# A change to a kernel

A Trainium2 kernel in raw Bass. Each change is traced through the code before it is run; then its result is given, and at the end why.

## The kernel

This version passes the check below. Parts that the changes do not touch are left out, as marked.

~~~python
import concourse.bass as bass
from concourse import mybir
from contextlib import ExitStack
def xattn_block_kernel(nc, x, ctx_in, wq, wk, wv, wo, w1, w2, columns, rows, out):
    f32, f16, i32 = mybir.dt.float32, mybir.dt.float16, mybir.dt.int32
    ALU, ACT, AX = mybir.AluOpType, mybir.ActivationFunctionType, mybir.AxisListType
    NBATCH, SQ, E = x.shape
    SK = ctx_in.shape[1]
    F = w1.shape[1]
    H = 16
    HD = E // H
    P = 128
    KT = E // P
    MT = F // P
    PAIRS = NBATCH // 2
    TOK = 2 * SQ
    TT = TOK // P
    NTOK = NBATCH * SQ
    CTOK = NBATCH * SK
    CSTART = [0, 128, 256, 384, CTOK - P]
    CTT = len(CSTART)
    CCH = CTOK // 2
    SK2 = 2 * SK
    NG = H // 2
    FILLS = [(0, 1, 2), (3, 4, 5), (6, 7)]
    NF = len(FILLS) * TT
    EPS = 1e-5
# ... lines 28 to 33 stand in the diff
        pos = slot // 2
        return 2 * ((pos % 2) * 4 + pos // 2) + slot % 2
    x_t = x.rearrange("b s e -> (b s) e").rearrange("(t p) e -> p t e", p=P)
    out_t = out.rearrange("b s e -> (b s) e").rearrange("(t p) e -> p t e", p=P)
    ctx_rows = ctx_in.rearrange("b s e -> (b s) e")
    stack = ExitStack()
    with stack:
        def sb(name, shape, dt):
            return stack.enter_context(nc.sbuf_tensor(name, shape, dt))
        def sem(name):
            return stack.enter_context(nc.semaphore(name))
        x_sb = sb("x_sb", [P, NTOK // P, E], f32)
        shared = sb("shared", [P, H * TOK], f32)
        shared_g = sb("shared_g", [P, MT * TOK], f32)
# ... lines 48 to 52 left out
        c_sb = in_shared(f32, CTT * E, "p (t e) -> p t e", e=E)
        wraw = {n: in_shared(f32, KT * E, "p (c n) -> p c n", n=E) for n in ("q", "k", "v")}
        wraw["o"] = sb("raw_o", [P, KT, E], f32)
        wraw["1"] = shared_g[:, 0:KT * F].rearrange("p (c n) -> p c n", n=F)
        wraw["2"] = shared_g[:, KT * F:KT * F + MT * E].rearrange("p (c n) -> p c n", n=E)
        wp = {n: sb(f"parts_{n}", [P, 2] + list(wraw[n].shape[1:]), f16) for n in wraw}
        cols = sb("cols", [P, 6 * KT + MT], f32)
        lng = {1: cols[:, 0:KT], 2: cols[:, 2 * KT:3 * KT]}
        lnb = {1: cols[:, KT:2 * KT], 2: cols[:, 3 * KT:4 * KT]}
        bcol = {"q": cols[:, 4 * KT:5 * KT], "k": cols[:, 5 * KT:6 * KT], "1": cols[:, 6 * KT:6 * KT + MT]}
        brows = sb("brows", [P, 3, E], f32)
        brow = {n: brows[:, j, :] for j, n in enumerate(("v", "o", "2"))}
        lnb1_rep = in_shared(f32, KT * P, "p (c n) -> p c n", n=P)
        bfull = {n: sb(f"bfull_{n}", [P, MT if n == "1" else KT], f32) for n in bcol}
        bscaled = {n: sb(f"bscaled_{n}", [P, KT], f32) for n in ("q", "k")}
        bv_full = sb("bv_full", [P, E], f32)
        bv_scaled = sb("bv_scaled", [P, E], f32)
# ... lines 70 to 74 left out
        scale_up = sb("scale_up", [P, 6], f32)
# ... lines 76 to 80 left out
        COL = {"q": 0, "k": 1, "v": 2, "1": 3, "o": 4, "2": 5}
# ... lines 82 to 87 left out
        c_hat = in_shared(f32, CTT * E, "p (t e) -> p t e", e=E)
        c_parts = in_shared(f16, CTT * E, "p (a t e) -> p a t e", a=2, e=E)
# ... lines 90 to 94 left out
        v_all = sb("v_all", [SK, NBATCH, E], f32)
        k_cur = sb("k_cur", [P, H, SK2], f16)
        v_cur = sb("v_cur", [SK, 2, H, 32], f32)
        x_hat = sb("x_hat", [P, TT, E], f32)
        x_parts = sb("x_parts", [P, 2, TT, E], f16)
# ... lines 100 to 109 left out
        o_nat = sb("o_nat", [P, TT, E], f32)
        o_parts = sb("o_parts", [P, 2, TT, E], f16)
        onT = sb("onT", [P, 2, KT, TOK], f16)
        x_res = sb("x_res", [P, TT, E], f32)
        x1 = sb("x1", [P, TT, E], f32)
        x1_res = sb("x1_res", [P, TT, E], f32)
        y_hat = sb("y_hat", [P, TT, E], f32)
        y_parts = sb("y_parts", [P, 2, TT, E], f16)
        yT = sb("yT", [P, 2, KT, TOK], f16)
        g_full = sb("g_full", [P, 2, TOK], f32)
        g_parts = shared_g[:, :].bitcast(f16).rearrange("p (a m n) -> p a m n", a=2, m=MT)
        g_hi, g_lo = g_parts[:, 0], g_parts[:, 1]
# ... lines 122 to 128 stand in the diff
        def half16(b):
            return bank[:, b, :].bitcast(f16)
        def transposed(half, first=4):
            return half16(first + half).rearrange("p (a k n) -> p a k n", a=2, k=KT)
        ld_c = [sem(f"ld_c{i}") for i in range(2)]
        ld_x = [sem(f"ld_x{i}") for i in range(PAIRS)]
        ld_w = {n: sem(f"ld_w{n}") for n in wraw}
        ld_cols, ld_rows = sem("ld_cols"), sem("ld_rows")
        pool_const = sem("pool_const")
        consts_ready = sem("consts_ready")
        lnb_rep_ready = sem("lnb_rep_ready")
        ln_step = {n: sem(f"ln_step_{n}") for n in ("c", "1", "rest", "2")}
        hat_ready = {n: sem(f"hat_ready_{n}") for n in ("c", "1", "2")}
        hi_ready = {n: sem(f"hi_ready_{n}") for n in ("c", "1", "2", "o")}
        rest_ready = sem("rest_ready")
# ... lines 144 to 146 left out
        bias_mm = {"a": sem("bias_mm_a"), "b": sem("bias_mm_b")}
        gained = {"a": sem("gained_a_ready"), "b": sem("gained_b_ready")}
# ... lines 149 to 151 left out
        scales_ready = {"a": sem("scales_ready_a"), "b": sem("scales_ready_b")}
        whi_ready = {n: sem(f"whi_{n}") for n in wraw}
        wlo_ready = {n: sem(f"wlo_{n}") for n in wraw}
        k_mm, khi_ready, klo_ready = sem("k_mm"), sem("khi_ready"), sem("klo_ready")
# ... lines 156 to 179 left out
        def _(sp):
            for i, (lo, hi) in enumerate(((0, 4), (4, 5))):
# ... lines 182 to 184 left out
            for n, w in (("k", wk), ("v", wv), ("q", wq)):
                sp.dma_start(wraw[n][:, :, :], w.rearrange("(c p) n -> p c n", p=P)).then_inc(ld_w[n], 16)
            sp.dma_start(x_sb[:, 0:TT, :], x_t[:, 0:TT, :]).then_inc(ld_x[0], 16)
            sp.dma_start(wraw["1"][:, :, :], w1.rearrange("(c p) n -> p c n", p=P)).then_inc(ld_w["1"], 16)
            for hh in range(2):
                for c1 in range(2):
                    src = wo.rearrange("(c k h r) n -> c h r k n", c=2, k=2, h=2)[c1, hh]
                    at = hh * 64 + c1 * 32
                    sp.dma_start(wraw["o"][at:at + 32, :, :], src).then_inc(ld_w["o"], 16)
            sp.dma_start(wraw["2"][:, :, :], w2.rearrange("(c p) n -> p c n", p=P)).then_inc(ld_w["2"], 16)
            for i in range(1, PAIRS):
                sp.dma_start(x_sb[:, i * TT:(i + 1) * TT, :], x_t[:, i * TT:(i + 1) * TT, :]).then_inc(ld_x[i], 16)
# ... lines 197 to 210 left out
            def store(f, t0, t1):
                for t in range(t0, t1):
                    sp.wait_ge(out_ready, f * TT + t + 1)
                    sp.dma_start(out_t[:, bass.ds(f * TT + t, 1), :], x1_res[:, t:t + 1, :]).then_inc(out_stored, 16)
            pack_q(0)
            pack_q(1)
            with sp.Fori(0, PAIRS - 2) as i:
# ... lines 218 to 220 left out
            store(PAIRS - 2, 0, TT)
            store(PAIRS - 1, 0, TT)
            sp.wait_ge(out_stored, 16 * TT * PAIRS)
        @block.gpsimd
        def _(pool):
            made = [0]
            def const_step(ins):
                made[0] += 1
                ins.then_inc(pool_const, 1)
# ... lines 230 to 240 left out
            for first in (0, 16):
                const_step(pool.affine_select(out=selector[96:128, :], in_=selector[96:128, :],
                                              compare_op=ALU.not_equal, fill=SEL, base=-first,
# ... lines 244 to 247 left out
            def share_magnitudes(g):
                pool.wait_ge(amax_ready[g], 6 if g == "a" else 4)
                pool.partition_all_reduce(amax_all[g][:, :], amax[g][:, :], P,
                                          bass.bass_isa.ReduceOp.max).then_inc(amax_shared[g], 1)
                pool.wait_ge(amax_shared[g], 1)
            def copy_v(a):
                wait(pool, pv_done, a * 4)
                pool.tensor_copy(v_cur[:, :, :, 0:HD],
                                 v_all[:, bass.ds(2 * a, 2), :].rearrange("p b (h d) -> p b h d", h=H))\
# ... lines 257 to 260 left out
                pool.tensor_tensor(x_res[:, :, :], x_sb[:, bass.ds(a * TT, TT), :],
                                   brow["o"][:, None, :].broadcast_to([P, TT, E]), ALU.add).then_inc(xres_ready, 1)
                pool.wait_ge(xres_ready, a + 1)
            def x1_with_bias(a):
                pool.wait_ge(x1_ready, a * TT + TT)
                wait(pool, out_stored, a * TT * 16)
                pool.tensor_tensor(x1_res[:, :, :], x1[:, :, :],
                                   brow["2"][:, None, :].broadcast_to([P, TT, E]), ALU.add).then_inc(x1res_ready, 1)
                pool.wait_ge(x1res_ready, a + 1)
            def normalise_x(a):
# ... lines 271 to 281 stand in the diff
                pool.tensor_tensor(x_parts[:, 0], x_hat[:, :, :], zero[:, :, None].broadcast_to([P, TT, E]), ALU.add)\
                    .then_inc(hi_ready["1"], 1)
                pool.wait_ge(hi_ready["1"], a + 1)
                pool.tensor_tensor(x_parts[:, 1], x_hat[:, :, :], x_parts[:, 0], ALU.subtract)\
                    .then_inc(lo_ready["1"], 1)
                pool.wait_ge(lo_ready["1"], a + 1)
            share_magnitudes("a")
            share_magnitudes("b")
            for b in range(NBATCH // 2):
                pool.wait_ge(v_copied, b + 1)
                pool.tensor_tensor(v_all[:, 2 * b:2 * b + 2, :], v_all[:, 2 * b:2 * b + 2, :],
                                   bv_scaled[0:SK, None, :].broadcast_to([SK, 2, E]), ALU.add).then_inc(v_ready, 1)
                pool.wait_ge(v_ready, b + 1)
            pool.wait_ge(ld_rows, 16)
            for i in range(PAIRS):
                pool.wait_ge(ld_x[i], 16)
# ... lines 298 to 302 left out
            with pool.Fori(0, PAIRS - 3) as i:
# ... lines 304 to 306 left out
            x1_with_bias(PAIRS - 2)
            x1_with_bias(PAIRS - 1)
        @block.scalar
        def _(act):
            def hi_part(n, a, src, dst):
                act.wait_ge(hat_ready[n], a + 1)
                act.activation(dst[:, 0], src[:, :, :], ACT.Copy).then_inc(hi_ready[n], 1)
            act.dma_start(cols[:, :], columns).then_inc(ld_cols, 16)
            act.dma_start(brows[:, :, :], rows.partition_broadcast(P)).then_inc(ld_rows, 16)
            act.wait_ge(pool_const, CONSTS)
            act.activation(k_cur[96:128, :, :], selector[96:128, :, None].broadcast_to([32, H, SK2]),
                           ACT.Copy).then_inc(consts_ready, 1)
            hi_part("c", 0, c_hat, c_parts)
            def context_hi(t):
                act.wait_ge(cT_done, t + 1)
                act.activation(cT[:, 0, :, t * P:CSTART[t] + P],
# ... lines 323 to 340 stand in the diff
                    act.activation(k_hi[:, h, c * CCH:(c + 1) * CCH], bank[:, K_BANKS[2 * h + c], 0:CCH], ACT.Identity,
# ... lines 342 to 356 stand in the diff
                    b0 = 2 * (s % 2)
                    act.activation(probs[:, 2 * s:2 * s + 2, :], bank[0:SK, b0:b0 + 2, :], ACT.Exp,
                                   scale=sc_exp[0:SK, :]).then_inc(exp_done, 1)
            def copy_o(a, g):
                act.wait_ge(pv_done, 4 * a + g + 1)
                act.activation(oT[:, g, :], bank[:, 4 + g % 2, :], ACT.Copy).then_inc(oT_ready, 1)
            def back(a):
                for t in range(TT):
                    act.wait_ge(onat_ready, TT * a + t + 1)
                    act.activation(o_parts[:, 0, t, :], o_nat[:, t, :], ACT.Copy).then_inc(hi_ready["o"], 1)
                act.wait_ge(onT_done, 2 * a + 1)
                act.activation(onT[:, :, :, 0:SQ], transposed(0), ACT.Copy).then_inc(onT_first, 1)
            def split_y(a):
                for t in range(TT):
                    act.wait_ge(hat_ready["2"], TT * a + t + 1)
                    act.activation(y_parts[:, 0, t, :], y_hat[:, t, :], ACT.Copy).then_inc(hi_ready["2"], 1)
            def copy_yT(f):
                act.wait_ge(yT_done, 2 * f + 1)
                act.activation(yT[:, :, :, 0:SQ], transposed(0), ACT.Copy).then_inc(yT_first, 1)
            def gelus(f, m0, m1):
                for m in range(m0, m1):
                    act.wait_ge(f1_done, f * MT + m + 1)
                    if m >= 2:
                        act.wait_ge(glo_ready, f * MT + m - 1)
                    act.activation(g_full[:, m % 2, :], bank[:, 6 + m % 2, :], ACT.Gelu,
                                   bias=bfull["1"][:, m:m + 1], scale=scale_dn[:, 3:4]).then_inc(gelu_done, 1)
                    act.wait_ge(gelu_done, f * MT + m + 1)
                    act.activation(g_hi[:, m, :], g_full[:, m % 2, :], ACT.Copy, scale=scale_up[:, 3:4])\
                        .then_inc(ghi_ready, 1)
            def pair(a, mlp=True, nxt=True):
                if mlp:
                    gelus(a - 1, 0, MT)
                first = 2 if mlp else 5
                exps(a, 0, first)
                if nxt:
                    queries_hi(a + 1, 0)
                exps(a, first, first + 1)
                if nxt:
                    queries_hi(a + 1, 1)
                exps(a, first + 1, 6)
                copy_o(a, 0)
                exps(a, 6, 8)
                for g in range(1, 4):
                    copy_o(a, g)
                back(a)
                split_y(a)
# ... lines 403 to 416 stand in the diff
                pair(i + 1)
            pair(PAIRS - 1, nxt=False)
            gelus(PAIRS - 1, 0, MT)
        @block.vector
        def _(dve):
            def row_stats(n, t, src):
                dve.bn_stats(ln_buf[n]["st"][:, t, :], src).then_inc(ln_step[n], 1)
            def inv_std(n, a, tiles, between=None):
                b = ln_buf[n]
                steps = tiles + 10 + 3 * NEWTON
                at = a * steps
                k = tiles
                between = dict(between or {})
                def results(more):
                    nonlocal k
                    if k - tiles in between:
                        between.pop(k - tiles)()
                    dve.wait_ge(ln_step[n], at + k)
                    k += more
                def vec(x):
                    return b[x][:, :]
                results(3)
                mean_e, mean_o = b["st"][:, :, 1], b["st"][:, :, 4]
                dve.tensor_tensor(vec("b"), mean_e, mean_o, ALU.subtract).then_inc(ln_step[n], 1)
                dve.tensor_tensor(vec("c"), b["st"][:, :, 2], b["st"][:, :, 5], ALU.add).then_inc(ln_step[n], 1)
                dve.tensor_tensor(vec("a"), mean_e, mean_o, ALU.add).then_inc(ln_step[n], 1)
                results(3)
                dve.tensor_tensor(vec("h"), vec("b"), vec("b"), ALU.mult).then_inc(ln_step[n], 1)
                dve.tensor_scalar(vec("y"), vec("c"), 1.0 / E, EPS, ALU.mult, ALU.add).then_inc(ln_step[n], 1)
                dve.tensor_scalar(vec("mean"), vec("a"), 0.5, None, ALU.mult).then_inc(ln_step[n], 1)
                results(1)
                dve.scalar_tensor_tensor(vec("v"), vec("h"), 0.25, vec("y"), ALU.mult, ALU.add)\
                    .then_inc(ln_step[n], 1)
                results(2)
                dve.tensor_scalar(vec("h").bitcast(i32), vec("v").bitcast(i32), 1, None,
                                  ALU.logical_shift_right).then_inc(ln_step[n], 1)
                dve.tensor_scalar(vec("c"), vec("v"), -0.5, None, ALU.mult).then_inc(ln_step[n], 1)
                results(1)
                dve.tensor_scalar(vec("y").bitcast(i32), vec("h").bitcast(i32), -1.0, RSQRT_SEED,
                                  ALU.mult, ALU.add).then_inc(ln_step[n], 1)
                for _ in range(NEWTON):
                    results(1)
                    dve.tensor_tensor(vec("a"), vec("y"), vec("y"), ALU.mult).then_inc(ln_step[n], 1)
                    results(1)
                    dve.tensor_tensor(vec("b"), vec("a"), vec("c"), ALU.mult).then_inc(ln_step[n], 1)
                    results(1)
                    dve.scalar_tensor_tensor(vec("y"), vec("b"), 1.5, vec("y"), ALU.add, ALU.mult)\
                        .then_inc(ln_step[n], 1)
                results(0)
                assert k == steps and not between, (k, steps, between)
            def normalised(n, t, src, hat):
                b = ln_buf[n]
                return dve.tensor_scalar(hat[:, t, :], src, b["mean"][:, t:t + 1], b["y"][:, t:t + 1],
                                         ALU.subtract, ALU.mult)
            def all_normalised(n, src, tiles, hat):
                for t in range(tiles):
                    ins = normalised(n, t, src(t), hat)
                ins.then_inc(hat_ready[n], 1)
            def lo_part(n, a, src, dst):
                dve.wait_ge(hi_ready[n], a + 1)
                dve.tensor_tensor(dst[:, 1], src[:, :, :], dst[:, 0], ALU.subtract).then_inc(lo_ready[n], 1)
            def gain(n, products):
                dve.wait_ge(bias_mm["a"], products)
                for c in range(KT):
                    dve.tensor_scalar(wraw[n][:, c, :], wraw[n][:, c, :], lng[1][:, c:c + 1], None, ALU.mult)\
                        .then_inc(gained["a"], 1)
            def magnitude(col, group, src, axis):
                dve.tensor_reduce(amax[group][:, col:col + 1], src, axis, ALU.max, apply_absolute_value=True)\
                    .then_inc(amax_ready[group], 1)
            def scales(group, lo, hi, pairs):
# ... lines 487 to 501 left out
                dve.tensor_scalar(scale_dn[:, lo:hi], inv[:, lo:hi], 1.0 / 16, None, ALU.mult).then_inc(s, 1)
                dve.wait_ge(s, k + 3)
                dve.reciprocal(scale_up[:, lo:hi], scale_dn[:, lo:hi]).then_inc(s, 1)
                dve.wait_ge(s, k + 4)
            def weight_lo(n, src):
                dve.wait_ge(whi_ready[n], 1)
                dve.scalar_tensor_tensor(wp[n][:, 1].rearrange("p c n -> p (c n)"),
                                         src.rearrange("p c n -> p (c n)"), scale_up[:, COL[n]:COL[n] + 1],
                                         wp[n][:, 0].rearrange("p c n -> p (c n)"),
                                         ALU.mult, ALU.subtract).then_inc(wlo_ready[n], 1)
            dve.wait_ge(ld_cols, 16)
            dve.tensor_copy(lnb1_rep[:, :, :], lnb[1][:, :, None].broadcast_to([P, KT, P])).then_inc(lnb_rep_ready, 1)
            dve.wait_ge(ld_c[0], 16)
            dve.wait_ge(ld_c[1], 16)
            for t in range(CTT):
                row_stats("c", t, c_sb[:, t, :])
            inv_std("c", 0, CTT, {14: lambda: gain("k", 1)})
            all_normalised("c", lambda t: c_sb[:, t, :], CTT, c_hat)
            gain("v", 2)
            gain("q", 3)
            dve.wait_ge(gained["a"], 3 * KT)
            for n in ("k", "v", "q"):
                magnitude(COL[n], "a", wraw[n][:, :, :], AX.XY)
            dve.tensor_tensor(bfull["q"][:, :], bank[:, 6, 0:KT], bcol["q"][:, :], ALU.add).then_inc(consts_ready, 1)
            dve.tensor_tensor(bfull["k"][:, :], bank[:, 6, KT:2 * KT], bcol["k"][:, :], ALU.add)\
                .then_inc(consts_ready, 1)
            dve.wait_ge(ld_rows, 16)
            dve.tensor_tensor(bv_full[:, :], bank[:, 5, 0:E], brow["v"][:, :], ALU.add).then_inc(consts_ready, 1)
            dve.wait_ge(consts_ready, 4)
            magnitude(3, "a", bfull["q"][:, :], AX.X)
            magnitude(4, "a", bfull["k"][:, :], AX.X)
            magnitude(5, "a", bv_full[:, :], AX.X)
            dve.wait_ge(pool_const, CONSTS)
            for u in range(2):
                dve.tensor_reduce(evenodd[:, u:u + 1], blocks[:, u:8:2], AX.X, ALU.add).then_inc(consts_ready, 1)
            def scales_a():
                scales("a", 0, 3, None)
                for n in ("q", "k"):
                    dve.tensor_scalar(bscaled[n][:, :], bfull[n][:, :], scale_up[:, COL[n]:COL[n] + 1], None, ALU.mult)
                dve.tensor_scalar(bv_scaled[:, :], bv_full[:, :], scale_up[:, 2:3], None, ALU.mult)
                dve.tensor_tensor(sc_exp0[:, :], scale_dn[:, 0:1], scale_dn[:, 1:2], ALU.mult)\
                    .then_inc(scales_ready["a"], 1)
                dve.wait_ge(scales_ready["a"], 1)
                dve.tensor_scalar(sc_exp[:, :], sc_exp0[:, :], float(HD) ** -0.5, None, ALU.mult)\
                    .then_inc(scales_ready["a"], 1)
            def context_lo(t):
                dve.wait_ge(cT_hi, t + 1)
                dve.tensor_copy(cT[:, 1, :, t * P:CSTART[t] + P],
                                half16(t % 4)[:, 2 * P:4 * P].rearrange("p (k n) -> p k n", k=KT)
                                [:, :, t * P - CSTART[t]:]).then_inc(cT_lo, 1)
            lo_part("c", 0, c_hat, c_parts)
            scales_a()
# ... lines 554 to 571 stand in the diff
                dve.wait_ge(khi_ready, kk + 1)
                dve.scalar_tensor_tensor(k_lo[:, h, c * CCH:(c + 1) * CCH], bank[:, K_BANKS[kk], 0:CCH],
                                         bscaled["k"][:, h:h + 1], k_hi[:, h, c * CCH:(c + 1) * CCH],
                                         ALU.add, ALU.subtract).then_inc(klo_ready, 1)
# ... lines 576 to 585 stand in the diff
                    dve.tensor_copy(xT[:, :, :, half * SQ:(half + 1) * SQ], transposed(half, first))\
                        .then_inc(xT_ready, 1)
            def queries_lo(a, h, first=4):
                dve.wait_ge(qhi_ready, a * KT + h + 1)
                dve.scalar_tensor_tensor(q_lo[:, h, :], bank[:, first + h, :], bscaled["q"][:, h:h + 1],
                                         q_hi[:, h, :], ALU.add, ALU.subtract).then_inc(qlo_ready, 1)
            def maxima(a, *fills):
                for fill in fills:
                    t, groups = fill // len(FILLS), FILLS[fill % len(FILLS)]
                    dve.wait_ge(s_done, a * NF + fill + 1)
                    s0, s1 = 2 * groups[0], 2 * groups[-1] + 2
                    dve.tensor_reduce(smax[:, t, s0:s1],
                                      bank[:, fill % 4, 0:(s1 - s0) * SK].rearrange("p (h k) -> p h k", k=SK),
                                      AX.X, ALU.max).then_inc(smax_ready, 1)
            def max_scaled(a):
                dve.wait_ge(smax_ready, (a + 1) * NF)
                dve.tensor_scalar(m_parts[:, :, 0, :], smax[:, :, :], -1.0 / SEL, None, ALU.mult)\
                    .then_inc(mhi_ready, 1)
                dve.wait_ge(mhi_ready, a + 1)
                dve.scalar_tensor_tensor(m_parts[:, :, 1, :], smax[:, :, :], -1.0 / SEL, m_parts[:, :, 0, :],
                                         ALU.mult, ALU.subtract).then_inc(m_ready, 1)
            def max_rows(a):
# ... lines 608 to 610 left out
                for g0, g1 in ((0, 2), (2, NG)):
                    dve.tensor_copy(qpack[96:128, g0:g1, :], mT[96:128, None, :].broadcast_to([32, g1 - g0, TOK]))\
                        .then_inc(m_rows, 1)
            def normalise_o(a, t):
                dve.wait_ge(on_done, TT * a + t + 1)
                o_ps = bank[:, t, :].rearrange("p (s d) -> p s d", d=32)
                dve.reciprocal(rden[:, t, :], o_ps[:, :, HD]).then_inc(rden_ready, 1)
                dve.wait_ge(rden_ready, TT * a + t + 1)
                dve.tensor_tensor(o_nat[:, t, :].rearrange("p (s d) -> p s d", d=HD), o_ps[:, :, 0:HD],
                                  rden[:, t, :, None].broadcast_to([P, H, HD]), ALU.mult).then_inc(onat_ready, 1)
            def o_lo(a, t):
                dve.wait_ge(hi_ready["o"], TT * a + t + 1)
                dve.tensor_tensor(o_parts[:, 1, t, :], o_nat[:, t, :], o_parts[:, 0, t, :], ALU.subtract)\
                    .then_inc(lo_ready["o"], 1)
            def back(a, waiting=None, between=None):
# ... lines 626 to 636 left out
                def x1_stats(t):
                    dve.wait_ge(x1_ready, TT * a + t + 1)
                    row_stats("2", t, x1[:, t, :])
                for t in range(TT):
                    dve.wait_ge(wo_done, TT * a + t + 1)
                    dve.scalar_tensor_tensor(x1[:, t, :], bank[:, t, 0:E], sc_vo[:, :], x_res[:, t, :],
                                             ALU.mult, ALU.add).then_inc(x1_ready, 1)
# ... lines 644 to 646 left out
                inv_std("2", a, TT, between)
                wait(dve, hi_ready["2"], TT * a)
                for t in range(TT):
                    normalised("2", t, x1[:, t, :], y_hat).then_inc(hat_ready["2"], 1)
# ... lines 651 to 653 left out
            def y_lo(a, t):
                dve.wait_ge(hi_ready["2"], TT * a + t + 1)
                dve.tensor_tensor(y_parts[:, 1, t, :], y_hat[:, t, :], y_parts[:, 0, t, :], ALU.subtract)\
# ... lines 657 to 660 left out
            def gelu_lo(f, m):
                dve.wait_ge(ghi_ready, f * MT + m + 1)
                dve.scalar_tensor_tensor(g_lo[:, m, :], g_full[:, m % 2, :], scale_up[:, 3:4], g_hi[:, m, :],
                                         ALU.mult, ALU.subtract).then_inc(glo_ready, 1)
            def outputs(f, t, first=6):
                if t == 0:
                    dve.wait_ge(x1res_ready, f + 1)
                dve.wait_ge(f2_done, f * TT + t + 1)
                dve.scalar_tensor_tensor(x1_res[:, t, :], bank[:, first + (t % 2 if first else t), 0:E], sc_12[:, :], x1_res[:, t, :],
                                         ALU.mult, ALU.add).then_inc(out_ready, 1)
            def mask_k(a):
                wait(dve, st_done, a * NG)
                for u in range(2):
# ... lines 674 to 702 stand in the diff
            dve.wait_ge(scales_ready["b"], 1)
            lo_part("1", 1, x_hat, x_parts)
            weight_lo("o", wraw["o"][:, :, :])
            copy_xT(1)
            queries_lo(1, 0)
# ... lines 708 to 713 stand in the diff
            def pair(a, nxt=True):
                f = a - 1
                maxima(a, *range(7))
                gelu_lo(f, 0)
                maxima(a, 7, 8)
                gelu_lo(f, 1)
                maxima(a, 9, 10)
                gelu_lo(f, 2)
                maxima(a, 11)
# ... lines 723 to 731 left out
                if nxt:
                    queries_lo(a + 1, 0)
                    queries_lo(a + 1, 1)
# ... lines 735 to 740 left out
            with dve.Fori(0, PAIRS - 2) as i:
                pair(i + 1)
            pair(PAIRS - 1, nxt=False)
            for m in range(MT):
                gelu_lo(PAIRS - 1, m)
            for t in range(TT):
                outputs(PAIRS - 1, t, first=0)
        @block.tensor
        def _(pe):
            def split_product(dst, lhs, rhs, tiles):
                terms = [(c, a, b) for c in range(tiles) for a, b in ((0, 0), (0, 1), (1, 0))]
                for n, (c, a, b) in enumerate(terms):
                    mm = pe.matmul(dst, lhs(a, c), rhs(b, c), start=(n == 0), stop=(n == len(terms) - 1))
                return mm
            pe.wait_ge(lnb_rep_ready, 1)
            for n in ("k", "v", "q"):
                pe.wait_ge(ld_w[n], 16)
                if n == "v":
                    for c in range(KT):
                        mm = pe.matmul(bank[:, 5, 0:E], lnb1_rep[:, c, :], wraw["v"][:, c, :],
                                       start=(c == 0), stop=(c == KT - 1))
                else:
                    for h in range(KT):
                        for c in range(KT):
                            at = COL[n] * KT + h
# ... lines 766 to 780 stand in the diff
            for t in range(CTT):
                if t >= 4:
                    pe.wait_ge(cT_lo, t - 3)
                for part in range(2):
                    for c in range(KT):
                        at = (part * KT + c) * P
                        tr = pe.transpose(half16(t % 4)[:, at:at + P], c_parts[:, part, t, c * P:(c + 1) * P],
                                          ident16[:, :])
                tr.then_inc(cT_done, 1)
            pe.wait_ge(cT_lo, CTT)
            def transpose_parts(parts, hi, lo, a, tiles, done, first=4):
                for t in range(TT):
                    half = t // 2
                    if tiles == TT or t == 0:
                        pe.wait_ge(hi, a * tiles + t % tiles + 1)
                        pe.wait_ge(lo, a * tiles + t % tiles + 1)
                    for part in range(2):
                        for c in range(KT):
                            at = (t % 2) * P
                            tr = pe.transpose(transposed(half, first)[:, part, c, at:at + P],
                                              parts[:, part, t, c * P:(c + 1) * P], ident16[:, :])
                    if t % 2:
                        tr.then_inc(done, 1)
            def queries(a, first=4):
                pe.wait_ge(xT_ready, 2 * a + 2)
                for h in range(KT):
                    split_product(bank[:, first + h, :], lambda part, k: wp["q"][:, part, k, h * P:(h + 1) * P],
                                  lambda part, k: xT[:, part, k, :], KT).then_inc(q_done, 1)
            pe.wait_ge(wlo_ready["k"], 1)
# ... lines 810 to 820 stand in the diff
            def values_of(batches):
                for b in batches:
                    mm = split_product(bank[0:SK, 4 + b // 2, (b % 2) * E:(b % 2 + 1) * E],
                                       lambda part, k: cT[:, part, k, b * SK:(b + 1) * SK],
                                       lambda part, k: wp["v"][:, part, k, :], KT)
                    if b % 2:
# ... lines 827 to 832 stand in the diff
                    t, groups = fill // len(FILLS), FILLS[fill % len(FILLS)]
                    kb = t // (TT // 2) * SK
                    if fill == 0:
                        pe.wait_ge(kcur_ready, 2 * a + 2)
                        pe.wait_ge(qpack_ready, (a + 1) * 12 * 16)
                        wait(pe, x1_ready, a * TT)
                    if fill >= 4:
                        pe.wait_ge(smax_ready, a * NF + fill - 3)
                    for u, g in enumerate(groups):
                        mm = pe.matmul(bank[:, fill % 4, u * SK2:(u + 1) * SK2], qpack[0:96, g, t * P:(t + 1) * P],
                                       k_cur[0:96, 2 * g:2 * g + 2, kb:kb + SK], start=True, stop=True)
                    mm.then_inc(s_done, 1)
# ... lines 845 to 850 left out
            def scores_t(a, s):
# ... lines 852 to 857 left out
                for u in range(2):
                    for b in range(2):
                        mm = pe.matmul(bank[0:SK, 2 * (s % 2) + u, b * SQ:(b + 1) * SQ],
                                       k_cur[:, 2 * s + u, b * SK:(b + 1) * SK], qpack[:, s, b * SQ:(b + 1) * SQ],
                                       start=True, stop=True)
                mm.then_inc(st_done, 1)
            def values(a, g):
# ... lines 865 to 869 left out
                for b in range(2):
                    for c in range(4):
                        mm = pe.matmul(bank[32 * c:32 * c + 32, 4 + g % 2, b * SQ:(b + 1) * SQ],
                                       v_cur[:, b, head_of(4 * g + c), :], probs[:, 4 * g + c, b * SQ:(b + 1) * SQ],
                                       start=True, stop=True, tile_position=(0, 32 * c), skip_group_check=True)
                mm.then_inc(pv_done, 1)
            def rows_of_outputs(a):
                pe.wait_ge(exp_done, (a + 1) * NG)
                for groups in ((0, 1, 2), (3,)):
                    pe.wait_ge(oT_ready, 4 * a + groups[-1] + 1)
                    for t in range(TT):
                        for g in groups:
                            tr = pe.transpose(bank[:, t, g * P:(g + 1) * P], oT[:, g, t * P:(t + 1) * P],
# ... lines 883 to 885 left out
            def output_projection(a):
                pe.wait_ge(wlo_ready["o"], 1)
                for t in range(TT):
                    if t % 2 == 0:
                        pe.wait_ge((onT_first, onT_second)[t // 2], a + 1)
                    split_product(bank[:, t, 0:E], lambda part, k: onT[:, part, k, t * P:(t + 1) * P],
                                  lambda part, k: wp["o"][:, part, k, :], KT).then_inc(wo_done, 1)
            def transpose_y(a):
                transpose_parts(y_parts, hi_ready["2"], lo_ready["2"], a, TT, yT_done)
            def hidden(f, m):
# ... lines 896 to 898 left out
                if m >= 2:
                    pe.wait_ge(gelu_done, f * MT + m - 1)
                split_product(bank[:, 6 + m % 2, :], lambda part, k: wp["1"][:, part, k, m * P:(m + 1) * P],
                              lambda part, k: yT[:, part, k, :], KT).then_inc(f1_done, 1)
            def mlp_out(f, t, k0=0, k1=MT, first=6):
                if t == 0 and first:
                    pe.wait_ge(gelu_done, f * MT + MT)
                    pe.wait_ge(glo_ready, f * MT + MT)
                if t >= 2 and k0 == 0 and first:
                    pe.wait_ge(out_ready, f * TT + t - 1)
                terms = [(k, part, wpart) for k in range(k0, k1) for part, wpart in ((0, 0), (0, 1), (1, 0))]
                for k, part, wpart in terms:
                    mm = pe.matmul(bank[:, first + (t % 2 if first else t), 0:E],
                                   (g_hi, g_lo)[part][:, k, t * P:(t + 1) * P], wp["2"][:, wpart, k, :],
                                   start=(k == 0 and (part, wpart) == (0, 0)),
                                   stop=(k == MT - 1 and (part, wpart) == (1, 0)))
                if k1 == MT:
                    mm.then_inc(f2_done, 1)
            def pair(a, mlp=True, nxt=True):
# ... lines 918 to 973 left out
                if mlp:
                    mlp_out(f, 3, 5, MT)
# ... lines 976 to 979 left out
            with pe.Fori(0, PAIRS - 2) as i:
                pair(i + 1)
            pair(PAIRS - 1, nxt=False)
            f = PAIRS - 1
# ... lines 984 to 986 left out
            for m in range(MT):
                if m + 2 < MT:
                    hidden(f, m + 2)
                pe.wait_ge(ghi_ready, f * MT + m + 1)
                pe.wait_ge(glo_ready, f * MT + m + 1)
                for t in range(TT):
                    mlp_out(f, t, m, m + 1, first=0)
# ... lines 994 to 1012 left out
~~~

## The check

Each version is built for the chip and then run in the instruction-level simulator with its race detector on. The run must end, and the outputs must be finite and agree with the reference within bounds. A version can fail by a data race, a semaphore race, a deadlock, NaN or inf, wrong values, a read of memory that it has not written, or a refusal by the build. The simulator fills memory that was never written with NaN and refuses most reads of bytes that still belong to an earlier tile.

## Change 1, to the kernel above

~~~diff
--- before.py
+++ after.py
@@ -28,6 +28,8 @@
     SEL = 32768.0
     RSQRT_SEED = float(0x5F3759DF)
     NEWTON = 3
+    REST = (PAIRS - 2) * TT
+    W1_BIAS = 400
     K_BANKS = (6, 7, 4, 5)
     CONSTS = 13
     def head_of(slot):
@@ -122,7 +124,7 @@
         def ln_buffers(n, w):
             small = {x: sb(f"ln{n}_{x}", [P, w], f32) for x in ("mean", "v", "h", "a", "b", "c", "y")}
             return dict(st=sb(f"ln{n}_st", [P, w, 6], f32), **small)
-        ln_buf = {"rest": ln_buffers("rest", (PAIRS - 1) * TT), "2": ln_buffers("2", TT)}
+        ln_buf = {"rest": ln_buffers("rest", REST), "2": ln_buffers("2", TT)}
         for n, w in (("c", CTT), ("1", TT)):
             ln_buf[n] = {x: t[:, 0:w] if x != "st" else t[:, 0:w, :] for x, t in ln_buf["rest"].items()}
         bank = stack.enter_context(nc.psum_tensor("bank", [P, 8, 512], f32))
@@ -271,11 +273,11 @@
                 pool.wait_ge(hi_ready["1"], a)
                 pool.wait_ge(lo_ready["1"], a)
                 pool.tensor_tensor(x_hat[:, :, :], x_sb[:, bass.ds(a * TT, TT), :],
-                                   ln_buf["rest"]["mean"][:, bass.ds((a - 1) * TT, TT), None].broadcast_to([P, TT, E]),
+                                   ln_buf["rest"]["mean"][:, bass.ds((a - 2) * TT, TT), None].broadcast_to([P, TT, E]),
                                    ALU.subtract).then_inc(centred, 1)
                 pool.wait_ge(centred, a - 1)
                 pool.tensor_tensor(x_hat[:, :, :], x_hat[:, :, :],
-                                   ln_buf["rest"]["y"][:, bass.ds((a - 1) * TT, TT), None].broadcast_to([P, TT, E]),
+                                   ln_buf["rest"]["y"][:, bass.ds((a - 2) * TT, TT), None].broadcast_to([P, TT, E]),
                                    ALU.mult).then_inc(hat_ready["1"], 1)
                 pool.wait_ge(hat_ready["1"], a + 1)
                 pool.wait_ge(xT_done, 2 * a)
@@ -323,18 +325,16 @@
                                half16(t % 4)[:, 0:2 * P].rearrange("p (k n) -> p k n", k=KT)
                                [:, :, t * P - CSTART[t]:], ACT.Copy)\
                     .then_inc(cT_hi, 1)
+            def weight_hi(n):
+                act.activation(wp[n][:, 0], wraw[n][:, :, :], ACT.Copy, scale=scale_up[:, COL[n]:COL[n] + 1])\
+                    .then_inc(whi_ready[n], 1)
+            act.wait_ge(scales_ready["a"], 1)
+            act.wait_ge(gained["a"], 3 * KT)
+            weight_hi("k")
             for t in range(CTT):
                 context_hi(t)
-            act.wait_ge(scales_ready["a"], 1)
-            act.wait_ge(gained["a"], 3 * KT)
-            for n in ("k", "q", "v"):
-                act.activation(wp[n][:, 0], wraw[n][:, :, :], ACT.Copy, scale=scale_up[:, COL[n]:COL[n] + 1])\
-                    .then_inc(whi_ready[n], 1)
-            act.wait_ge(ld_cols, 16)
-            act.wait_ge(bias_mm["b"], 1)
-            for c in range(KT):
-                act.activation(wraw["1"][:, c, :], wraw["1"][:, c, :], ACT.Copy, scale=lng[2][:, c:c + 1])\
-                    .then_inc(gained["b"], 1)
+            weight_hi("q")
+            weight_hi("v")
             for h in range(KT):
                 for c in range(2):
                     act.wait_ge(k_mm, 2 * h + c + 1)
@@ -342,15 +342,17 @@
                                    bias=bscaled["k"][:, h:h + 1]).then_inc(khi_ready, 1)
                     if (h, c) == (0, 0):
                         hi_part("1", 0, x_hat, x_parts)
+            act.wait_ge(ld_cols, 16)
+            act.wait_ge(bias_mm["b"], 1)
+            for c in range(KT):
+                act.activation(wraw["1"][:, c, :], wraw["1"][:, c, :], ACT.Copy, scale=lng[2][:, c:c + 1])\
+                    .then_inc(gained["b"], 1)
             def queries_hi(a, h, first=4):
                 if h == 0:
                     wait(act, qpack_ready, a * 12 * 16)
                 act.wait_ge(q_done, a * KT + h + 1)
                 act.activation(q_hi[:, h, :], bank[:, first + h, :], ACT.Identity, bias=bscaled["q"][:, h:h + 1])\
                     .then_inc(qhi_ready, 1)
-            def weights_b(n):
-                act.activation(wp[n][:, 0], wraw[n][:, :, :], ACT.Copy, scale=scale_up[:, COL[n]:COL[n] + 1])\
-                    .then_inc(whi_ready[n], 1)
             def exps(a, s0, s1):
                 for s in range(s0, s1):
                     act.wait_ge(st_done, a * NG + s + 1)
@@ -403,14 +405,13 @@
                 copy_yT(a)
             queries_hi(0, 0, first=2)
             queries_hi(0, 1, first=2)
-            act.wait_ge(scales_ready["b"], 1)
-            weights_b("o")
             for b in range(NBATCH // 2):
                 act.wait_ge(v_mm, b + 1)
                 act.activation(v_all[:, 2 * b:2 * b + 2, :], bank[0:SK, 4 + b, :].rearrange("p (b n) -> p b n", b=2),
                                ACT.Copy).then_inc(v_copied, 1)
-            for n in ("1", "2"):
-                weights_b(n)
+            act.wait_ge(scales_ready["b"], 1)
+            for n in ("o", "1", "2"):
+                weight_hi(n)
             hi_part("1", 1, x_hat, x_parts)
             pair(0, mlp=False)
             with act.Fori(0, PAIRS - 2) as i:
@@ -554,18 +555,8 @@
             dve.wait_ge(ld_x[0], 16)
             for t in range(TT):
                 row_stats("1", t, x_sb[:, t, :])
-            dve.wait_ge(bias_mm["b"], 1)
-            dve.tensor_tensor(bfull["1"][:, :], bank[:, 7, 0:MT], bcol["1"][:, :], ALU.add).then_inc(consts_ready, 1)
-            for t in range(4):
-                context_lo(t)
-            weight_lo("k", wraw["k"][:, :, :])
-            context_lo(4)
-            for i in range(1, PAIRS):
-                dve.wait_ge(ld_x[i], 16)
-            def rest_stats(t0, t1):
-                for t in range(t0, t1):
-                    row_stats("rest", t, x_sb[:, TT + t, :])
-            inv_std("1", 0, TT, {k: (lambda t=t: rest_stats(t, t + 1)) for t, k in enumerate((6, 9, 11, 13, 15, 17))})
+            inv_std("1", 0, TT, {0: lambda: weight_lo("k", wraw["k"][:, :, :]),
+                                 **{k: (lambda t=t: context_lo(t)) for t, k in enumerate((3, 6, 9, 11, 13))}})
             all_normalised("1", lambda t: x_sb[:, t, :], TT, x_hat)
             def keys_lo(kk):
                 h, c = kk // 2, kk % 2
@@ -576,10 +567,8 @@
             keys_lo(0)
             lo_part("1", 0, x_hat, x_parts)
             weight_lo("q", wraw["q"][:, :, :])
-            dve.wait_ge(consts_ready, 7)
-            magnitude(3, "b", bfull["1"][:, :], AX.X)
-            for kk in range(1, 4):
-                keys_lo(kk)
+            keys_lo(1)
+            keys_lo(2)
             def copy_xT(a, first=4):
                 for half in range(2):
                     dve.wait_ge(xT_done, 2 * a + half + 1)
@@ -674,29 +663,33 @@
                     dve.tensor_scalar(k_cur[0:96, u:H:2, :], kpack[:, :, bass.ds(a * SK2, SK2)],
                                       evenodd[0:96, u:u + 1], None, ALU.mult).then_inc(kcur_ready, 1)
             copy_xT(0, first=0)
+            keys_lo(3)
             weight_lo("v", wraw["v"][:, :, :])
+            dve.wait_ge(bias_mm["b"], 1)
+            dve.tensor_tensor(bfull["1"][:, :], bank[:, 7, W1_BIAS:W1_BIAS + MT], bcol["1"][:, :], ALU.add)\
+                .then_inc(consts_ready, 1)
+            dve.wait_ge(consts_ready, 7)
+            magnitude(3, "b", bfull["1"][:, :], AX.X)
             dve.wait_ge(ld_w["o"], 64)
             magnitude(1, "b", wraw["o"][:, :, :], AX.XY)
+            queries_lo(0, 0, first=2)
+            queries_lo(0, 1, first=2)
             dve.wait_ge(gained["b"], KT)
             magnitude(0, "b", wraw["1"][:, :, :], AX.XY)
-            queries_lo(0, 0, first=2)
-            queries_lo(0, 1, first=2)
             dve.wait_ge(ld_w["2"], 16)
             magnitude(2, "b", wraw["2"][:, :, :], AX.XY)
-            rest_stats(6, (PAIRS - 1) * TT)
+            dve.wait_ge(ld_x[1], 16)
+            for t in range(TT):
+                row_stats("1", t, x_sb[:, TT + t, :])
             dve.wait_ge(kpack_loaded, 12 * 16)
             mask_k(0)
             scales("b", 3, 6, None)
             dve.tensor_tensor(sc_vo[:, :], scale_dn[:, 2:3], scale_dn[:, 4:5], ALU.mult)
             dve.tensor_tensor(sc_12[:, :], scale_dn[:, 3:4], scale_dn[:, 5:6], ALU.mult)\
                 .then_inc(scales_ready["b"], 1)
-            inv_std("rest", 0, (PAIRS - 1) * TT,
+            inv_std("1", 1, TT,
                     {k: (lambda fill=fill: maxima(0, fill)) for fill, k in enumerate((0, 3, 6, 7, 9, 11, 13, 15))})
-            dve.tensor_copy(ln_buf["rest"]["h"][:, :], ln_buf["rest"]["y"][:, :]).then_inc(rest_ready, 1)
-            for t in range(TT):
-                ins = dve.tensor_scalar(x_hat[:, t, :], x_sb[:, TT + t, :], ln_buf["rest"]["mean"][:, t:t + 1],
-                                        ln_buf["rest"]["y"][:, t:t + 1], ALU.subtract, ALU.mult)
-            ins.then_inc(hat_ready["1"], 1)
+            all_normalised("1", lambda t: x_sb[:, TT + t, :], TT, x_hat)
             maxima(0, *range(8, NF))
             max_scaled(0)
             max_rows(0)
@@ -708,6 +701,12 @@
             queries_lo(1, 1)
             weight_lo("1", wraw["1"][:, :, :])
             mask_k(1)
+            for i in range(2, PAIRS):
+                dve.wait_ge(ld_x[i], 16)
+            for t in range(REST):
+                row_stats("rest", t, x_sb[:, 2 * TT + t, :])
+            inv_std("rest", 0, REST)
+            dve.tensor_copy(ln_buf["rest"]["h"][:, :], ln_buf["rest"]["y"][:, :]).then_inc(rest_ready, 1)
             weight_lo("2", wraw["2"][:, :, :])
             back(0)
             copy_yT(0)
@@ -766,15 +765,15 @@
                             mm = pe.matmul(bank[:, 6, at:at + 1], wraw[n][:, c, h * P:(h + 1) * P],
                                            lnb[1][:, c:c + 1], start=(c == 0), stop=(c == KT - 1))
                 mm.then_inc(bias_mm["a"], 1)
-            def w1_bias():
+            def w1_bias(m0, m1):
                 pe.wait_ge(ld_w["1"], 16)
                 pe.wait_ge(ld_cols, 16)
-                for m in range(MT):
+                for m in range(m0, m1):
                     for c in range(KT):
-                        mm = pe.matmul(bank[:, 7, m:m + 1], wraw["1"][:, c, m * P:(m + 1) * P], lnb[2][:, c:c + 1],
-                                       start=(c == 0), stop=(c == KT - 1))
-                mm.then_inc(bias_mm["b"], 1)
-            w1_bias()
+                        mm = pe.matmul(bank[:, 7, W1_BIAS + m:W1_BIAS + m + 1], wraw["1"][:, c, m * P:(m + 1) * P],
+                                       lnb[2][:, c:c + 1], start=(c == 0), stop=(c == KT - 1))
+                return mm
+            w1_bias(0, 6)
             pe.wait_ge(pool_const, 4)
             pe.wait_ge(hi_ready["c"], 1)
             pe.wait_ge(lo_ready["c"], 1)
@@ -810,11 +809,10 @@
             pe.wait_ge(consts_ready, 6)
             for h in range(KT):
                 for c in range(2):
-                    if 2 * h + c == 1:
-                        pe.wait_ge(consts_ready, 7)
                     split_product(bank[:, K_BANKS[2 * h + c], 0:CCH],
                                   lambda part, k: wp["k"][:, part, k, h * P:(h + 1) * P],
                                   lambda part, k: cT[:, part, k, c * CCH:(c + 1) * CCH], KT).then_inc(k_mm, 1)
+            w1_bias(6, MT).then_inc(bias_mm["b"], 1)
             transpose_parts(x_parts, hi_ready["1"], lo_ready["1"], 0, 1, xT_done, first=0)
             pe.wait_ge(wlo_ready["q"], 1)
             queries(0, first=2)
@@ -827,6 +825,7 @@
                         mm.then_inc(v_mm, 1)
             pe.wait_ge(klo_ready, 2 * KT)
             pe.wait_ge(wlo_ready["v"], 1)
+            pe.wait_ge(consts_ready, 7)
             values_of(range(NBATCH))
             def scores(a, *fills):
                 for fill in fills:
~~~

### Trace

1. The diff, hunk by hunk.
- Constants: `REST = (PAIRS - 2) * TT`, `W1_BIAS = 400`.
- `ln_buf["rest"]` shrinks to width REST; "c" and "1" remain views of it.
- Pool `normalise_x`: index `(a - 2) * TT`.
- ScalarE: `weight_hi("k")` moves ahead of `context_hi`; the in-place gain of `wraw["1"]` moves behind the key loop; `weight_hi("o")` moves behind the `v_all` copies.
- VectorE: `weight_lo("k")` and `context_lo` go inside `inv_std("1", 0)`; the `bfull["1"]` add moves behind `keys_lo(3)` and reads bank 7 columns 400 onward; pair 1 gets `inv_std("1", 1)`; "rest" statistics move behind `mask_k(1)`.
- TensorE: `w1_bias` is split into (0, 6) and (6, MT); the wait `consts_ready, 7` leaves the key loop and stands before `values_of`.

2. Sizes. `K_BANKS` has four entries, so KT = 2, E = 256. 512-column banks give TOK = 512, TT = 4, NF = 12. `values_of` uses bank `4 + b // 2`, at most 7, so NBATCH is at most 8. CTOK exceeds 512 and `6 * SK` fits a bank, so SK is at most 85 and NBATCH = 6 gives at most 510; hence NBATCH = 8, PAIRS = 4, REST = 8, CCH at most 320. REST holds CTT = 5 and TT = 4. The input shapes are left out, so MT is known only as above 5, from `mlp_out(f, 3, 5, MT)`.

3. Deadlock at the start? ScalarE now waits `scales_ready["a"], 1` before `context_hi`. VectorE runs `lo_part("c", 0)` (needs `hi_part("c")`, earlier on ScalarE), then `scales_a()`, neither needing `cT_hi`. TensorE's fifth transpose waits `cT_lo, 1`, given by `context_lo(0)` inside `inv_std("1", 0)`, which needs `cT_hi` 1, given after `weight_hi("k")`. No cycle. The `between` keys: k - tiles takes 0, 3, 6, 7, 9, 10 up to 19, so 0, 3, 6, 9, 11, 13 all fire and the assert holds.

4. Written-bits in bank 7. `w1_bias(0, 6)` writes columns 400 to 405; the keys with kk = 1 write 0:320 with `start`; `w1_bias(6, MT)` then writes 406 onward. The Trainium skill, "PSUM — Partial Sum Buffer", states that a first matmul clears bits over the bank but leaves data, and that matmuls finish in program order. Each group closes before the next opens, so every value survives, and columns 0:320 and 400 onward are disjoint.

5. Who else is in bank 7 while `w1_bias(6, MT)` writes? TensorE issues the four key products (`k_mm` 1 to 4, banks 6, 7, 4, 5) and goes directly into `w1_bias(6, MT)`, whose only waits are `ld_w["1"], 16` and `ld_cols, 16`, both met long before. ScalarE, at h = 0, c = 1, runs `act.wait_ge(k_mm, 2)` and then reads `bank[:, K_BANKS[1], 0:CCH]`, bank 7, all 128 partitions, raising `khi_ready` to 2. VectorE `keys_lo(1)` waits `khi_ready, 2` and reads the same bank, raising `klo_ready` to 2. Does TensorE wait for either before its writes? The next such wait is `pe.wait_ge(klo_ready, 2 * KT)`, placed after `queries(0, first=2)`, later than `w1_bias(6, MT)`. Do the readers wait for the writes? ScalarE's `bias_mm["b"], 1` wait comes after the key loop; VectorE's comes after `keys_lo(3)` and `weight_lo("v")`. So when MT exceeds 6, the matmuls into bank 7 columns 406 onward are unordered against both reads of columns 0:CCH. The same skill page states that two engines on one bank and quadrant collide even at disjoint columns. With MT = 6 the loop would be empty and `return mm` would fail in the build; the weights' power-of-two sizes point to MT = 8, with writes to columns 406 and 407. Finding: a PSUM bank conflict, with no ordering edge on any schedule. In time it is also likely: ScalarE does `hi_part("1", 0)` between kk = 0 and kk = 1, which delays its bank 7 read.

6. The removed wait `consts_ready, 7` at kk = 1. It ordered the key write in bank 7 behind the `bfull["1"]` read. That read now waits `bias_mm["b"], 1`, raised by the last matmul, after the key products. ScalarE's read of bank 7 is finished by then, because `keys_lo(1)` waited `khi_ready, 2` earlier on VectorE. The next TensorE write, `values_of` with b = 6, 7 into bank 7, sits behind the new `consts_ready, 7`. Count: ScalarE 1, three bias adds, two `evenodd` reductions make 6, the `bfull["1"]` add makes 7. Closed by that wait.

7. In-place gain of `wraw["1"]`. ScalarE waits `bias_mm["b"], 1`, so both halves of `w1_bias` read ungained weights. `magnitude(0, "b")` waits `gained["b"], KT`. A cycle? TensorE raises `bias_mm["b"]` without needing anything later than `wlo_ready["k"]`, `cT_lo` and `consts_ready, 6`. `queries_lo(0, 0)` needs `qhi_ready`, which ScalarE gives after the gain. None forms.

8. `copy_xT(0, first=0)` before `keys_lo(3)`: it waits `xT_done`, which needs `lo_ready["1"]` 1, given earlier; `keys_lo(3)` needs `khi_ready` 4 only. TensorE's `klo_ready, 4` is then met. `values_of` needs `consts_ready` 7 and `wlo_ready["v"]`, both from VectorE before `scales("b")`. ScalarE's `v_all` copies need `v_mm`, then `scales_ready["b"]`; `scales("b")` needs four magnitudes, all still issued. No cycle appears in the printed lines.

9. `inv_std("1", 1)`. Steps per call: 4 + 10 + 9 = 23, so `at` = 23, and four new `row_stats("1")` bring `ln_step["1"]` to 27, matching the first wait at + k = 27. The buffers' earlier readers, the `all_normalised` of pair 0, are covered by `hat_ready["1"]` 1, then `hi_ready["1"]` 1 in `lo_part("1", 0)`. `x_hat` is rewritten after `lo_part("1", 0)`; TensorE waited `lo_ready`, and `copy_xT(0)` waited `xT_done`, which closes the chain. `hat_ready["1"]` reaches 2 as `hi_part("1", 1)` expects.

10. "rest" statistics. Tile t reads `x_sb[:, 8 + t]`, t = 0 to 7, after `ld_x[2]` and `ld_x[3]`. Pool reads index 0 for a = 2 and 4 for a = 3, ending at 8 = REST. They overwrite the "1" views, last read by pair 1's normalise, covered by `lo_part("1", 1)` waiting `hi_ready["1"], 2`. No wait for `rest_ready` is printed in `normalise_x`; what orders Pool's reads behind these statistics is in lines left out.

11. Weighing. Counts, indices and liveness close in steps 3 and 6 to 10. The one fault is step 5: TensorE writes to bank 7 unordered against ScalarE and VectorE reads of that bank. The bytes are disjoint, so values would stay right if the detector looked at bytes only; the check lists bank conflicts among data races. The forecast is a data race at bank 7 in the key phase.

Verdict before the run: it fails with a data race (chance of passing: 25 in 100).

### Result

The version failed with a data race.

~~~text
PsumBankConflict: PSUM bank conflict (core 0): Activation READ(bank) and the earlier PE WRITE(bank) both use PSUM bank 7, partitions 0-31, and nothing orders them: the earlier instruction is PE instruction #70 and engine Activation is only synchronized with PE instructions through #54.
Prior Instruction I-1682 :  PE Matmult out=[dt.float32@bank_set+3991:[[4096, 128], [1, 1]]] in=[dt.float32@cols_set+7:[[20, 128], [1, 1]], dt.float32@shared_g_set+1920:[[4096, 128], [1, 128]]] start_tensor_calc=False stop_tensor_calc=True tile_size=(128, 128) tile_position=(0, 0)  update:S[bias_mm_b]++1
Current Instruction I-348 : ACT Activation wait:S[k_mm]>=2 out=[dt.float16@shared_set+14036:[[16384, 128], [1, 308]]] in=[dt.float32@bank_set+3584:[[4096, 128], [1, 308]], dt.float32@bscaled_k_set:[[2, 128], [1, 1]], 1, 0] func=ActivationFunctionType.Identity  update:S[khi_ready]++1
~~~

## Trying a fix

Step 5 found this fault. PE instruction #70, the matmul that increments `bias_mm_b`, writes bank 7 through `w1_bias(6, MT)`; Activation's `khi_ready` read, ordered only through PE #54, uses the same bank. One wait for `klo_ready` 2 covers both readers, because `keys_lo(1)` follows `khi_ready` 2.

~~~diff
--- before.py
+++ after.py
@@ -813,4 +813,5 @@
                                   lambda part, k: wp["k"][:, part, k, h * P:(h + 1) * P],
                                   lambda part, k: cT[:, part, k, c * CCH:(c + 1) * CCH], KT).then_inc(k_mm, 1)
+            pe.wait_ge(klo_ready, 2)
             w1_bias(6, MT).then_inc(bias_mm["b"], 1)
             transpose_parts(x_parts, hi_ready["1"], lo_ready["1"], 0, 1, xT_done, first=0)
~~~

`klo_ready` reaches 2 only after both engines have read bank 7. No cycle appears: all four key products are already issued, and `keys_lo(1)` needs only earlier `hi_part("1", 0)`, `weight_hi("q")` and `khi_ready` 2. Later `klo_ready` increments follow on VectorE, so the count is safe. Columns 0:308 and 400 to 407 stay disjoint. The remaining risk is a second conflict hidden in left-out lines, which makes success likely rather than certain. Chance of passing: 84 in 100.

The patched version passed the check.

The pass shows the wait orders both bank 7 readers before the later bias writes. It cures the fault; no chip run was made. TensorE gives up overlapping these matmuls and the x transposes with `weight_lo("q")`. "needs only" omits `context_lo(4)` and `keys_lo(0)`, ahead of `keys_lo(1)` on VectorE; both can finish. Issuing the call after `pe.wait_ge(klo_ready, 2 * KT)` would need no new wait, untested.

## Why change 1 failed

The deciding rule comes from the Trainium skill, "PSUM — Partial Sum Buffer": two engines on one bank and quadrant collide even at different columns. Before the change, `w1_bias()` ran wholly ahead of the key products, so `k_mm` 2 came after every bias write. On a chip, an overlap in time would raise `PSUM_COLLISION` and likely corrupt `k_hi` (not run).

The trace in hindsight. Step 5 decided it, naming the reported pair. Some statements are inexact. Step 5 takes `pe.wait_ge(klo_ready, 2 * KT)` for the next wait that covers the readers; `pe.wait_ge(xT_ready, 2 * a + 2)` in `queries(0, first=2)` comes sooner, since `copy_xT(0, first=0)` follows `keys_lo(1)` on VectorE. It too stands behind the bias writes, so the finding is unchanged. Step 11 says that the check lists bank conflicts among data races; the printed check does not name them, and only the result shows the conflict counted as a data race. Step 4 has the kk = 1 keys write 0:320, which is the upper bound; they write 0:308. MT = 8 in step 5 was a guess from left-out shapes; column 407 and the `cols` row of 20 = 6 × 2 + 8 confirm it. Step 2's bound of 320 holds, since CCH is 308. The result settles step 11's doubt: the detector checks banks, not bytes only. The second pair, `keys_lo(1)` against the same writes, is not named in the message, and the patched version orders it too. Step 10 rested on an unprinted wait.

To carry over. When a matmul that writes spare columns of a PSUM bank is moved in TensorE's stream, list every ScalarE and VectorE read or write of that bank in the quadrants that the matmul writes, and check that each is ordered, directly or through other waits, against the moved matmul. Disjoint columns in the same bank and quadrant do not protect it.
